# A change to a kernel

A Trainium2 kernel in Tile for eight cores. Each change is traced through the code before it is run; then its result is given, and at the end why.

## The inputs

From the reference program:

~~~python
kernel_name = 'mk_recurrent_d1_jaxref_r8_056844'
~~~

The reference program's inputs, by name, type and shape, before any split over the cores:

~~~text
L0_attn_x: bfloat16 [1, 2048, 128]
L0_attn_Wq: bfloat16 [128, 1024]
L0_attn_Wk: bfloat16 [128, 1024]
L0_attn_Wv: bfloat16 [128, 1024]
L0_attn_Wo: bfloat16 [1024, 128]
L0_attn_W_feat: bfloat16 [64, 128]
L0_ffn_Wr1: bfloat16 [128, 32]
L0_ffn_br1: bfloat16 [32]
L0_ffn_Wr2: bfloat16 [32, 8]
L0_ffn_br2: bfloat16 [8]
L0_ffn_Ws1: bfloat16 [128, 512]
L0_ffn_bs1: bfloat16 [512]
L0_ffn_Ws2: bfloat16 [512, 128]
L0_ffn_bs2: bfloat16 [128]
L0_ffn_We1: bfloat16 [8, 128, 512]
L0_ffn_be1: bfloat16 [8, 512]
L0_ffn_We2: bfloat16 [8, 512, 128]
L0_ffn_be2: bfloat16 [8, 128]
~~~

## The kernel

This version passes the check below.

~~~python
import ml_dtypes
import numpy as np
import concourse.bass as bass
import concourse.tile as tile
from concourse import mybir
F32 = mybir.dt.float32
BF16 = mybir.dt.bfloat16
ACT = mybir.ActivationFunctionType
ALU = mybir.AluOpType
AX = mybir.AxisListType
C8 = ("core_a", "core_b", "hbm")
def input_shard_spec():
    return {
        "L0_attn_x": (None, C8, None),
        "L0_attn_Wq": (None, C8),
        "L0_attn_Wk": (None, C8),
        "L0_attn_Wv": (None, C8),
    }
SCHEDULE = """
R0.b0 K0.b1 LX.A R0c.V K1.b2 K0c.V Q0.b0 K1c.V R1.b1 V0.b2 K0s.V A0 R1c.V V0c.V Q0c.V B0 R2.b2 R2c.V
K2.b1 V1.b0 K1s.G Ra.V A0x.A K2c.V B0x.A Q1.b2 H0 Q0s.G Rb.V Q1c.V V1c.V A1 C0 H0e.A P2.G Q3.b1 Rx.A
Rc.V K3.b2 A1x.A Q3c.V Q1s.G Q3s.G V3.b0 H1 B1 C0x.A Rd.V K3c.V H1e.A C1 H2 Re.V K3s.G S00.b2 B1x.A
Q2.b1 V3c.V Rf.V H2e.V C1x.A V2.b0 H3 S00m.V V2c.V H3e.A C3 K2s.G Ry.A Q2c.V C3x.A Rg.V B3 H4 S11.b2
H4e.V S01.b1 Q2s.V S01m.V S10.b0 H5 S10m.V S11m.V Rh.V A2 B3x.A C2 H5e.A H6 H6e.V Y01.b1 Y01d.V
Y10.b0 P6.G A2x.A S31.b2 Ri.V C2x.A Y10d.V H7 Y01r.V Rj.V Y10r.V S31m.V H7e.A Y01u.V A3 A3x.A Y10u.V
B2 H8 P5.G Y11.b2 H8e.V Y00.b1 R3.b0 Y11d.V Y11r.V Y00d.V B2x.A H9 H9e.A P4.G P1.G Y11u.V Y00r.V F1
S30.b2 H10 R3c.V Y00u.V F5 H10e.V LS.A S20.b1 H11 S30m.V P7.G H11e.A P3.G G8.b0 S20m.V F1x.A G8a.V
G0.b2 H12 T0.b1 G0a.V S21.b0 F7 H12e.A F5x.A H13 G1.b2 T0c.V Y20.b1 H13e.A S21m.V H14 G1a.V F3 F7x.A
Y20d.V Y20r.V H14e.A Y21.b0 Y20u.V F3x.A Y30.b2 Y21d.V Y30d.V F2 Y21r.V Y31.b1 F6 Y30r.V Y21u.V
T2.b0 Y30u.V Y31d.V F2x.A Y31r.V T1.b2 Y31u.V T1c.V F4 T3.b1 T2c.A G3.b0 T3c.A XX G2.b2 G7.b1 G3a.V
G2a.V G7a.V F6x.A G5.b0 F4x.A G6.b2 G5a.V G6a.V G4.b1 G4a.V W0.b0 g0.A g1.A W1.b2 m0.V m1.V a0.V
END.V
"""
class InOrder:
    def __init__(self, tc, eng):
        self.tc, self.eng = tc, eng
    def __getattr__(self, name):
        fn = getattr(self.eng, name)
        def call(*args, **kwargs):
            return self.tc.keep_in_program_order(fn(*args, **kwargs))
        return call
def kernel(tc, ins, outs):
    nc = tc.nc
    pe, act_e, dve, pool = (InOrder(tc, e) for e in (nc.tensor, nc.scalar, nc.vector, nc.gpsimd))
    out = outs[0]
    x_in = ins["L0_attn_x"]
    groups = [list(range(8))]
    HD, NF, P, D = 64, 128, 128, 128
    V1 = HD + 1
    NC = 16
    zrow = nc.inline_tensor(np.zeros((1, 9, 512), ml_dtypes.bfloat16), name="zero_row")
    with tc.sbuf_pool(name="const", bufs=1) as cp, \
         tc.sbuf_pool(name="work", bufs=1) as wp, \
         tc.psum_pool(name="psum", bufs=1) as pp:
        def big(name="big"):
            return pp.tile([P, 2, 512], F32, name=name, tag="big", bufs=2)
        def small(shape, dt=F32, tag="b0"):
            return pp.tile(shape, dt, name=tag, tag=tag, bufs=1)
        xt = cp.tile([P, 2, D], BF16, name="xt")
        wq = cp.tile([P, P], BF16, name="wq")
        wk = cp.tile([P, P], BF16, name="wk")
        wv = cp.tile([P, P], BF16, name="wv")
        wf = cp.tile([P, NF], BF16, name="wf")
        w1 = cp.tile([P, 9, 512], BF16, name="w1")
        wl = cp.tile([P, 9, 512], BF16, name="wl")
        w1f = cp.tile([P, 9, 512], BF16, name="w1f")
        w2 = cp.tile([P, 9, 4, D], BF16, name="w2")
        wr1 = cp.tile([P, 32], BF16, name="wr1")
        br1b = cp.tile([32, 1], BF16, name="br1b")
        wr2b = cp.tile([33, 8], BF16, name="wr2b")
        b2 = cp.tile([9, D], BF16, name="b2")
        wo = cp.tile([P, 8, D], BF16, name="wo")
        We1 = ins["L0_ffn_We1"].rearrange("e c i -> c e i")
        We2 = ins["L0_ffn_We2"].rearrange("e (p j) c -> p e j c", j=4)
        def bcast(ap2d):
            return ap2d.broadcast_to([P] + list(ap2d.shape[1:]))
        Ws1 = ins["L0_ffn_Ws1"].rearrange("c (o i) -> c o i", o=1)
        def load_w1(eng, lo, hi):
            src = Ws1 if lo == 8 else We1[:, lo:hi, :]
            eng.dma_start(out=w1[1:P, lo:hi, :], in_=src[1:P])
            eng.dma_start(out=wl[1:P, lo:hi, :], in_=src[0:1].broadcast_to([P - 1, hi - lo, 512]))
        nc.sync.dma_start(out=xt[:], in_=x_in[0].rearrange("(p t) d -> p t d", t=2))
        load_w1(nc.scalar, 8, 9)
        nc.sync.dma_start(out=wl[0:1, :, :], in_=zrow[:, :, :])
        nc.sync.dma_start(out=w1[0:1, 8, :], in_=ins["L0_ffn_bs1"].rearrange("(o i) -> o i", o=1))
        nc.sync.dma_start(out=w1[0:1, 0:8, :], in_=ins["L0_ffn_be1"].rearrange("(o e) i -> o e i", o=1))
        load_w1(nc.sync, 0, 1)
        nc.sync.dma_start(out=wk[:], in_=ins["L0_attn_Wk"][:, :])
        nc.sync.dma_start(out=wq[:], in_=ins["L0_attn_Wq"][:, :])
        nc.sync.dma_start(out=wf[0:64, :], in_=ins["L0_attn_W_feat"][:, :])
        nc.sync.dma_start(out=wf[64:128, :], in_=ins["L0_attn_W_feat"][:, :])
        nc.sync.dma_start(out=wv[:], in_=ins["L0_attn_Wv"][:, :])
        nc.sync.dma_start(out=wr1[:], in_=ins["L0_ffn_Wr1"][:, :])
        nc.sync.dma_start(out=wr2b[0:32, :], in_=ins["L0_ffn_Wr2"][:, :])
        nc.sync.dma_start(out=wr2b[32:33, :], in_=ins["L0_ffn_br2"].rearrange("(o e) -> o e", o=1))
        nc.sync.dma_start(out=br1b[:], in_=ins["L0_ffn_br1"].rearrange("(p o) -> p o", o=1))
        nc.sync.dma_start(out=b2[0:8, :], in_=ins["L0_ffn_be2"][:, :])
        nc.sync.dma_start(out=b2[8:9, :], in_=ins["L0_ffn_bs2"].rearrange("(o c) -> o c", o=1))
        nc.sync.dma_start(out=w2[:, 8], in_=ins["L0_ffn_Ws2"].rearrange("(p j) c -> p j c", j=4))
        for lo, hi in ((1, 3), (3, 5), (5, 8)):
            load_w1(nc.sync, lo, hi)
        nc.sync.dma_start(out=w2[:, 0:4], in_=We2[:, 0:4])
        nc.sync.dma_start(out=w2[:, 4:8], in_=We2[:, 4:8])
        nc.sync.dma_start(out=wo[:], in_=ins["L0_attn_Wo"].rearrange("(b p) c -> p b c", p=P))
        zz = cp.tile([P, 512], BF16, name="zz")
        dve.memset(zz[:], 0.0)
        warm = big()
        for i in range(8):
            pe.matmul(warm[:, i % 2, :], zz[:, 0:P], zz[:], start=True, stop=True)
        r1 = wp.tile([33, 256], F32, name="r1")
        wt = wp.tile([P, 2, 9], F32, name="wt")
        wtT = wp.tile([9, 256], BF16, name="wtT")
        epst = cp.tile([P, 1], F32, name="epst")
        dve.memset(epst[:], 1e-5)
        neg = cp.tile([P, NF], BF16, name="neg")
        dve.memset(neg[:], -0.5)
        dve.memset(r1[32:33, :], 1.0)
        dve.memset(wt[:, :, 8:9], 1.0)
        wsc = cp.tile([P, 1], F32, name="wsc")
        act_e.activation(wsc[:], epst[:], ACT.Sqrt)
        ones = cp.tile([P, P], F32, name="ones")
        pool.memset(ones[:], 1.0)
        ident = cp.tile([P, P], BF16, name="ident")
        pool.affine_select(out=ident[:], in_=ones[:], compare_op=ALU.is_equal, fill=0.0,
                                base=0, pattern=[[-1, P]], channel_multiplier=1)
        ident_f = cp.tile([P, P], F32, name="ident_f")
        pool.affine_select(out=ident_f[:], in_=ones[:], compare_op=ALU.is_equal, fill=0.0,
                                base=0, pattern=[[-1, P]], channel_multiplier=1)
        cm = cp.tile([P, 4, P], F32, name="cm")
        for i in range(4):
            pool.affine_select(out=cm[:, i, :], in_=ones[:], compare_op=ALU.is_ge, fill=0.0,
                                    base=0, pattern=[[1, P]], channel_multiplier=-1)
        vaug = wp.tile([P, NC, 2, V1], BF16, name="vaug")
        pool.memset(vaug[:, :, :, HD:V1], 1.0 / NF)
        def fold(e, eng):
            eng.tensor_tensor(out=w1f[:, e, :], in0=w1[:, e, :], in1=wl[:, e, :], op=ALU.subtract)
        fold(8, pool)
        xnT = wp.tile([P, 256], BF16, name="xnT")
        xnF = wp.tile([P, 256], BF16, name="xnF")
        xlT = wp.tile([P, 256], BF16, name="xlT")
        xh = wp.tile([P, 2, D], BF16, name="xh")
        xn = wp.tile([P, 2, D], F32, name="xn")
        xl = wp.tile([P, 2, D], BF16, name="xl")
        st = wp.tile([P, 2, 6], F32, name="st")
        mv = wp.tile([P, 2, 2], F32, name="mv")
        rs = wp.tile([P, 2, 1], F32, name="rs")
        for t in range(2):
            dve.bn_stats(out=st[:, t, :], in_=xt[:, t, :])
            dve.bn_aggr(out=mv[:, t, :], in_=st[:, t, :])
        act_e.activation(rs[:], mv[:, :, 1:2], ACT.Sqrt, bias=epst[:])
        dve.reciprocal(rs[:], rs[:])
        tp = small([P, 2, P], BF16)
        for t in range(2):
            dve.tensor_scalar(out=xh[:, t, :], in0=xt[:, t, :], scalar1=mv[:, t, 0:1], scalar2=rs[:, t, :],
                                    op0=ALU.subtract, op1=ALU.mult)
            pe.transpose(tp[:, t, :], xh[:, t, :], ident[:])
        act_e.copy(xnT[:].rearrange("c (p t) -> c t p", t=2), tp[:])
        dve.tensor_copy(xnF[:], xnT[:])
        dve.memset(xnF[0:1, :], 1.0)
        fold(0, dve)
        XA = [wp.tile([P, 8, P], BF16, name=f"XA{u}") for u in range(2)]
        with tc.collective(replica_groups=groups, shared_outs=[x[:] for x in XA], sems=2) as cc:
            incs = [cc.remote_dma_broadcast_einops(XA[u][:], xnT[:, u * P:(u + 1) * P], remote_sem=cc.sems[u], repeat="R p f -> S p R f") for u in range(2)]
            for u in range(2):
                cc.wait_inc(cc.sems[u], incs[u], acquire=[XA[u][:]])
        for t in range(2):
            dve.tensor_scalar(out=xn[:, t, :], in0=xt[:, t, :], scalar1=mv[:, t, 0:1], scalar2=rs[:, t, :],
                                    op0=ALU.subtract, op1=ALU.mult)
        dve.tensor_tensor(out=xl[:], in0=xn[:], in1=xh[:], op=ALU.subtract)
        br1f = cp.tile([32, 1], F32, name="br1f")
        pool.tensor_copy(br1f[:], br1b[:])
        wr2f = cp.tile([33, 8], F32, name="wr2f")
        pool.tensor_copy(wr2f[:], wr2b[:])
        facc = wp.tile([P, 2, D], F32, name="facc")
        acts = {}
        tiles = {}
        def ffn1(e):
            ps = tiles["F", e] = big()
            psv = ps[:].rearrange("p a (b n) -> p (a b) n", b=2)
            for j in range(4):
                pe.matmul(psv[:, j, :], w1f[:, e, :].rearrange("p (m j) -> p j m", j=4)[:, j, :], xnF[:], start=True, stop=True)
        def ffn1_act(e):
            ps = tiles.pop(("F", e))
            act = acts[e] = wp.tile([P, 4, 256], BF16, name=f"act{e}")
            act_e.activation(act[:], ps[:].rearrange("p a (b n) -> p (a b) n", b=2), ACT.Silu)
        def ffn2(e, bank):
            act = acts[e]
            po = tiles["G", e] = small([P, 2, D], tag=bank)
            for t in range(2):
                if e == 8:
                    pe.matmul(po[:, t, :], wtT[:, t * P:(t + 1) * P], b2[:], start=True, stop=False)
                for j in range(4):
                    pe.matmul(po[:, t, :], act[:, j, t::2], w2[:, e, j, :], start=(e != 8 and j == 0), stop=(j == 3))
        def ffn2_acc(e):
            po = tiles.pop(("G", e))
            if e == 8:
                dve.tensor_copy(facc[:], po[:])
                return
            for t in range(2):
                dve.scalar_tensor_tensor(out=facc[:, t, :], in0=po[:, t, :], scalar=wt[:, t, e:e + 1], in1=facc[:, t, :], op0=ALU.mult, op1=ALU.add)
        warm = small([P, 256], tag="b1")
        for i in range(6):
            pe.matmul(warm[:], xnT[:, 0:P], xnT[:], start=True, stop=True)
        for e in (8, 0):
            ffn1(e)
            ffn1_act(e)
        def rt(nm, n=8):
            return wp.tile([P, 2, n], F32, name=nm)
        L, m8, dd, ex, pg, ge, us = (rt(n) for n in ("L", "m8", "dd", "ex", "pg", "ge", "us"))
        sm, ss = rt("sm", 1), rt("ss", 1)
        b8 = [P, 2, 8]
        def router(step, bank):
            def pst(shape, dt=F32):
                tiles["R"] = small(shape, dt, tag=bank)
                return tiles["R"]
            if step == "0":
                ps = pst([P, 2, P], BF16)
                for t in range(2):
                    pe.transpose(ps[:, t, :], xl[:, t, :], ident[:])
            elif step == "0c":
                dve.tensor_copy(xlT[:].rearrange("c (p t) -> c t p", t=2), tiles["R"][:])
            elif step == "1":
                ps = pst([32, 256])
                pe.matmul(ps[:], wr1[:], xnT[:], start=True, stop=False)
                pe.matmul(ps[:], wr1[:], xlT[:], start=False, stop=True)
            elif step == "1c":
                dve.tensor_scalar(out=r1[0:32, :], in0=tiles["R"][:], scalar1=br1f[:], scalar2=0.0, op0=ALU.add, op1=ALU.max)
            elif step == "2":
                lg = pst([P, 2, 8])
                for t in range(2):
                    pe.matmul(lg[:, t, :], r1[:, t::2], wr2f[:], start=True, stop=True)
            elif step == "2c":
                dve.tensor_copy(L[:], tiles["R"][:])
            elif step == "a":
                for t in range(2):
                    dve.max(out=m8[:, t, :], in_=L[:, t, :])
            elif step == "b":
                dve.tensor_tensor(out=dd[:], in0=L[:], in1=m8[:, :, 0:1].broadcast_to(b8), op=ALU.subtract)
                dve.tensor_tensor(out=ge[:], in0=L[:], in1=m8[:, :, 1:2].broadcast_to(b8), op=ALU.is_ge)
            elif step == "x":
                act_e.activation(ex[:], dd[:], ACT.Exp)
            elif step == "c":
                dve.reduce_sum(sm[:], ex[:], axis=AX.X)
            elif step == "d":
                dve.reciprocal(sm[:], sm[:])
            elif step == "e":
                dve.tensor_tensor(out=pg[:], in0=ex[:], in1=sm[:].broadcast_to(b8), op=ALU.mult)
            elif step == "f":
                dve.tensor_tensor(out=pg[:], in0=pg[:], in1=sm[:].broadcast_to(b8), op=ALU.subtract)
            elif step == "y":
                act_e.activation(us[:], pg[:], ACT.Exp, scale=0.5)
            elif step == "g":
                dve.tensor_tensor(out=us[:], in0=us[:], in1=ge[:], op=ALU.mult)
            elif step == "h":
                dve.reduce_sum(ss[:], us[:], axis=AX.X)
            elif step == "i":
                dve.reciprocal(ss[:], ss[:])
            elif step == "j":
                dve.tensor_tensor(out=wt[:, :, 0:8], in0=us[:], in1=ss[:].broadcast_to(b8), op=ALU.mult)
            elif step == "3":
                ps = pst([9, 256])
                for t in range(2):
                    pe.transpose(ps[:, t * P:(t + 1) * P], wt[:, t, :], ident_f[:])
            elif step == "3c":
                dve.tensor_copy(wtT[:], tiles["R"][:])
        def tokens(g):
            return XA[g % 2][:].rearrange("c r s -> c (r s)")[:, (g // 2) * 512:(g // 2 + 1) * 512]
        def chunk(g, i):
            return 8 * (g // 2) + 2 * i + g % 2
        G4 = 4
        kb = wp.tile([P, G4, 512], BF16, name="kb")
        ks = wp.tile([P, G4, 512], BF16, name="ks")
        qb = wp.tile([P, G4, 512], BF16, name="qb")
        qs = wp.tile([P, G4, 512], BF16, name="qs")
        kp = wp.tile([P, G4, 2, 4, NF], BF16, name="kp")
        kpT = wp.tile([P, G4, 2, 512], BF16, name="kpT")
        qpT = wp.tile([P, G4, 2, 512], BF16, name="qpT")
        sc = wp.tile([P, NC, 2, P], BF16, name="sc")
        Pf = wp.tile([P, NC, 2, V1], BF16, name="Pf")
        yb = wp.tile([P, NC, 2, HD], BF16, name="yb")
        YT = wp.tile([P, 8, 256], BF16, name="YT")
        pS = pp.tile([P, 2, V1], F32, name="pS")
        R = [slice(0, 64), slice(64, 128)]
        dn = wp.tile([P, NC, 2, 1], F32, name="dn")
        yall = wp.tile([P, 8, 256], BF16, name="yall")
        gs = wp.tile([P, 2, D], F32, name="gs")
        res = wp.tile([P, 2, D], BF16, name="res")
        pr = wp.tile([P, 2, D], F32, name="pr")
        engines = {"A": act_e, "V": dve, "G": pool}
        def copy(eng, dst, src, scale=None):
            if eng == "A":
                act_e.copy(dst, src) if scale is None else act_e.mul(dst, src, scale)
            elif scale is None:
                engines[eng].tensor_copy(dst, src)
            else:
                engines[eng].tensor_scalar(out=dst, in0=src, scalar1=scale, scalar2=None, op0=ALU.mult)
        def proj(kind, G, what, arg):
            w, b, s = {"K": (wk, kb, ks), "Q": (wq, qb, qs)}[kind]
            if what == "":
                ps = tiles[kind, G] = small([P, 512], tag=arg)
                pe.matmul(ps[:], w[:], tokens(G), start=True, stop=True)
            elif what == "c":
                copy(arg, b[:, G, :], tiles.pop((kind, G))[:])
            else:
                engines[arg].tensor_tensor(out=s[:, G, :], in0=b[:, G, :], in1=b[:, G, :], op=ALU.mult)
        def vproj(G, what, arg):
            if what == "":
                ps = tiles["V", G] = small([P, 4, P], tag=arg)
                for i in range(4):
                    pe.matmul(ps[:, i, :], tokens(G)[:, i * P:(i + 1) * P], wv[:], start=True, stop=True)
            else:
                ps = tiles.pop(("V", G))
                copy(arg, vaug[:, 4 * G:4 * G + 4, :, 0:HD], ps[:].rearrange("p i (a e) -> p i a e", a=2), 1.0 / NF)
        def feat_k(G, what):
            if what == "":
                ps = tiles["A", G] = big()
                psv = ps[:].rearrange("p a (i f) -> p a i f", i=4)
                for i in range(4):
                    tk = slice(i * P, (i + 1) * P)
                    for a in range(2):
                        pe.matmul(psv[:, a, i, :], kb[R[a], G, tk], wf[R[a], :], start=True, stop=False)
                    for a in range(2):
                        pe.matmul(psv[:, a, i, :], ks[R[a], G, tk], neg[R[a], :], start=False, stop=True)
            else:
                act_e.activation(kp[:, G], tiles.pop(("A", G))[:].rearrange("p a (i f) -> p a i f", i=4), ACT.Exp)
        def feat_T(kind, G, what):
            b, s, f = {"B": (kb, ks, kpT), "C": (qb, qs, qpT)}[kind]
            if what == "":
                ps = tiles[kind, G] = big()
                for a in range(2):
                    pe.matmul(ps[:, a, :], wf[R[a], :], b[R[a], G, :], start=True, stop=False)
                for a in range(2):
                    pe.matmul(ps[:, a, :], neg[R[a], :], s[R[a], G, :], start=False, stop=True)
            else:
                act_e.activation(f[:, G], tiles.pop((kind, G))[:], ACT.Exp)
        def scores(G, h, what, arg):
            if what == "":
                ps = tiles["S", G, h] = small([P, 2, 2, P], tag=arg)
                for i in range(2):
                    tk = slice((2 * h + i) * P, (2 * h + i + 1) * P)
                    for a in range(2):
                        pe.matmul(ps[:, i, a, :], kpT[:, G, a, tk], qpT[:, G, a, tk], start=True, stop=True)
            else:
                c = 4 * G + 2 * h
                ps = tiles.pop(("S", G, h))
                dve.tensor_tensor(out=sc[:, c:c + 2], in0=ps[:], in1=cm[:].rearrange("p (i a) k -> p i a k", i=2), op=ALU.mult)
        def chain(c, what, arg):
            if what == "":
                g, i = 2 * (c // 8) + c % 2, c % 8 // 2
                for a in range(2):
                    pe.matmul(pS[:, a, :], kp[:, g, a, i, :], vaug[:, 4 * g + i, a, :], start=(c == 0 and a == 0), stop=True, skip_group_check=True)
            else:
                copy(arg, Pf[:, c + 1], pS[:])
        def yout(G, h, what, arg):
            c0 = 4 * G + 2 * h
            d = dn[:, c0:c0 + 2]
            if what == "":
                ps = tiles["Y", G, h] = small([P, 2, 2, V1], tag=arg)
                for i in range(2):
                    c, q = chunk(G, 2 * h + i), c0 + i
                    tk = slice((2 * h + i) * P, (2 * h + i + 1) * P)
                    for a in range(2):
                        pe.matmul(ps[:, i, a, :], sc[:, q, a, :], vaug[:, q, a, :], start=True, stop=(c == 0))
                        if c > 0:
                            pe.matmul(ps[:, i, a, :], qpT[:, G, a, tk], Pf[:, c, a, :], start=False, stop=True)
            elif what == "d":
                dve.tensor_scalar(out=d, in0=tiles["Y", G, h][:, :, :, HD:V1], scalar1=1e-6, scalar2=None, op0=ALU.add)
            elif what == "r":
                dve.reciprocal(d, d)
            else:
                ps = tiles.pop(("Y", G, h))
                dve.tensor_tensor(out=yb[:, c0:c0 + 2], in0=ps[:, :, :, 0:HD], in1=d.broadcast_to([P, 2, 2, HD]), op=ALU.mult)
        def ytr(G, what, arg):
            if what == "":
                ps = tiles["T", G] = small([P, 4, P], BF16, tag=arg)
                for i in range(4):
                    pe.transpose(ps[:, i, :], yb[:, 4 * G + i].rearrange("p a e -> p (a e)"), ident[:])
            else:
                v, u = G // 2, G % 2
                copy(arg, YT[:, 4 * v:4 * v + 4, u * P:(u + 1) * P], tiles.pop(("T", G))[:])
        def exchange():
            with tc.collective(replica_groups=groups, shared_outs=[yall[:]], sems=1) as cc:
                (recv,) = cc.sems
                inc = cc.remote_dma_broadcast_einops(yall[:], YT[:], remote_sem=recv, rearrange="R P S F -> S P R F")
                cc.wait_inc(recv, inc, acquire=[yall[:]])
        def wout(t, bank):
            pw = tiles["W", t] = small([P, D], tag=bank)
            for hp in range(8):
                pe.matmul(pw[:], yall[:, hp, t::2], wo[:, hp, :], start=(hp == 0), stop=(hp == 7))
        def finish(step, t):
            if step == "g":
                act_e.activation(gs[:, t, :], facc[:, t, :], ACT.Silu)
            elif step == "m":
                dve.tensor_tensor(out=pr[:, t, :], in0=tiles["W", t][:], in1=gs[:, t, :], op=ALU.mult)
            else:
                dve.tensor_tensor(out=res[:, t, :], in0=pr[:, t, :], in1=xt[:, t, :], op=ALU.add)
        for token in SCHEDULE.split():
            name, _, arg = token.partition(".")
            k, rest = name[0], name[1:]
            if name == "XX":
                exchange()
            elif k == "W":
                wout(int(rest), arg)
            elif k in "gma" and rest in ("0", "1"):
                finish(k, int(rest))
            elif k == "L":
                act_e.activation(wsc[:], epst[:], ACT.Exp if rest == "X" else ACT.Silu)
            elif name == "END":
                finish("a", 1)
            elif k in "KQ":
                proj(k, int(rest[0]), rest[1:], arg)
            elif k == "V":
                vproj(int(rest[0]), rest[1:], arg)
            elif k == "A":
                feat_k(int(rest[0]), rest[1:])
            elif k in "BC":
                feat_T(k, int(rest[0]), rest[1:])
            elif k == "S":
                scores(int(rest[0]), int(rest[1]), rest[2:], arg)
            elif k == "H":
                chain(int(rest.rstrip("e")), "e" if rest.endswith("e") else "", arg)
            elif k == "Y":
                yout(int(rest[0]), int(rest[1]), rest[2:], arg)
            elif k == "T":
                ytr(int(rest[0]), rest[1:], arg)
            elif k == "R":
                router(rest, arg)
            elif k == "P":
                fold(int(rest), pool)
            elif k == "F":
                ffn1_act(int(rest[0])) if rest.endswith("x") else ffn1(int(rest))
            elif k == "G":
                ffn2_acc(int(rest[0])) if rest.endswith("a") else ffn2(int(rest), arg)
        every = wp.tile([P, 8, 2 * D], BF16, name="every")
        with tc.collective(replica_groups=groups, shared_outs=[every[:]], sems=1) as cc:
            (recv,) = cc.sems
            inc = cc.remote_dma_broadcast_einops(every[:], res[:].rearrange("p t d -> p (t d)"), remote_sem=recv, repeat="R p f -> S p R f")
            cc.wait_inc(recv, inc, acquire=[every[:]])
        nc.sync.dma_start(out=out[0].rearrange("(r p t) d -> p r (t d)", r=8, t=2), in_=every[:])
~~~

## The check

Each version is built for the chip and then run in the instruction-level simulator with its race detector on. The run must end, and the outputs must be finite and agree with the reference within bounds. A version can fail by a data race, a semaphore race, a deadlock, NaN or inf, wrong values, a read of memory that it has not written, or a refusal by the build. The simulator fills memory that was never written with NaN and refuses most reads of bytes that still belong to an earlier tile. Tile gives a tile its slot at its first write; tiles of one tag take their slots in the order in which the code first writes them, while other ready work may be reordered; a deadlock over slots is found when the kernel is built.

## Change 1, to the kernel above

~~~diff
--- before.py
+++ after.py
@@ -17,19 +17,19 @@
         "L0_attn_Wv": (None, C8),
     }
 SCHEDULE = """
-R0.b0 K0.b1 LX.A R0c.V K1.b2 K0c.V Q0.b0 K1c.V R1.b1 V0.b2 K0s.V A0 R1c.V V0c.V Q0c.V B0 R2.b2 R2c.V
-K2.b1 V1.b0 K1s.G Ra.V A0x.A K2c.V B0x.A Q1.b2 H0 Q0s.G Rb.V Q1c.V V1c.V A1 C0 H0e.A P2.G Q3.b1 Rx.A
-Rc.V K3.b2 A1x.A Q3c.V Q1s.G Q3s.G V3.b0 H1 B1 C0x.A Rd.V K3c.V H1e.A C1 H2 Re.V K3s.G S00.b2 B1x.A
-Q2.b1 V3c.V Rf.V H2e.V C1x.A V2.b0 H3 S00m.V V2c.V H3e.A C3 K2s.G Ry.A Q2c.V C3x.A Rg.V B3 H4 S11.b2
-H4e.V S01.b1 Q2s.V S01m.V S10.b0 H5 S10m.V S11m.V Rh.V A2 B3x.A C2 H5e.A H6 H6e.V Y01.b1 Y01d.V
-Y10.b0 P6.G A2x.A S31.b2 Ri.V C2x.A Y10d.V H7 Y01r.V Rj.V Y10r.V S31m.V H7e.A Y01u.V A3 A3x.A Y10u.V
-B2 H8 P5.G Y11.b2 H8e.V Y00.b1 R3.b0 Y11d.V Y11r.V Y00d.V B2x.A H9 H9e.A P4.G P1.G Y11u.V Y00r.V F1
-S30.b2 H10 R3c.V Y00u.V F5 H10e.V LS.A S20.b1 H11 S30m.V P7.G H11e.A P3.G G8.b0 S20m.V F1x.A G8a.V
-G0.b2 H12 T0.b1 G0a.V S21.b0 F7 H12e.A F5x.A H13 G1.b2 T0c.V Y20.b1 H13e.A S21m.V H14 G1a.V F3 F7x.A
-Y20d.V Y20r.V H14e.A Y21.b0 Y20u.V F3x.A Y30.b2 Y21d.V Y30d.V F2 Y21r.V Y31.b1 F6 Y30r.V Y21u.V
-T2.b0 Y30u.V Y31d.V F2x.A Y31r.V T1.b2 Y31u.V T1c.V F4 T3.b1 T2c.A G3.b0 T3c.A XX G2.b2 G7.b1 G3a.V
-G2a.V G7a.V F6x.A G5.b0 F4x.A G6.b2 G5a.V G6a.V G4.b1 G4a.V W0.b0 g0.A g1.A W1.b2 m0.V m1.V a0.V
-END.V
+K0.b0 Q0.b1 Q0c.A K1.b2 K0c.V K0s.V Q0s.G BR.G K1c.V K1s.G Q1.b0 P0.G LX.A V1.b1 V1c.V B0 B0x.A A0
+Q1c.V R0.b2 Q3.b1 A0x.A R0c.V Q1s.V V0.b0 R1.b2 A1 V0c.V R1c.V C0 Q3c.A R2.b2 A1x.A Q3s.V R2c.V H0
+H0e.V C0x.A Ra.V K2.b1 K3.b0 P2.G Q2.b2 H1 K3c.A B1 K2c.V B1x.A H1e.V Q2c.V K3s.V C1 Rb.V H2 V3.b2
+H2e.V K2s.G V3c.V C1x.A S01.b1 Rx.A S00.b0 H3 A2 B2 H3e.A P3.G S00m.V Rc.V H4 Y00.b2 S01m.V A2x.A
+S10.b0 V2.b1 Rd.V Q2s.G H4e.V Y00d.V Re.V B2x.A Y00r.V Rf.V P4.G H5 H5e.A C2 A3 S10m.V P1.G Y00u.V
+V2c.V H6 H6e.V S11.b2 Ry.A Y01.b0 C2x.A H7 A3x.A H7e.A S21.b1 Rg.V S11m.V Rh.V Y01d.V C3 P6.G Y11.b2
+Ri.V Y01r.V S21m.V C3x.A Y11d.V Rj.V H8 P7.G Y11r.V Y11u.V B3 Y10.b1 Y01u.V H8e.A B3x.A S20.b2 H9
+Y10d.V R3.b0 F2 H9e.A Y10r.V H10 S20m.V S30.b2 R3c.V Y10u.V LS.A S31.b0 Y20.b1 S30m.V S31m.V H10e.A
+Y20d.V F6 H11 F2x.A H11e.V T0.b2 T0c.V Y30.b0 P5.G Y30d.V Y30r.V F6x.A H12 F3 G8.b2 F3x.A H12e.V H13
+Y20r.V F5 Y30u.V F5x.A H13e.V G8a.V H14 Y20u.V Y21.b0 Y21d.V H14e.V T1.b2 F7 T1c.A Y21r.V Y31.b1
+Y21u.V Y31d.V F7x.A F4 Y31r.V G3.b2 Y31u.V T2.b0 G3a.V T3.b1 F0 T2c.V G7.b2 F4x.A G7a.V T3c.A F1
+F0x.A G5.b1 G5a.V G6.b2 G6a.V G2.b0 XX G4.b1 G2a.V G4a.V G0.b2 G0a.V F1x.A G1.b0 G1a.V g0.A W0.b1
+g1.A W1.b2 m0.V m1.V a0.V END.V
 """
 class InOrder:
     def __init__(self, tc, eng):
@@ -57,6 +57,7 @@
         def small(shape, dt=F32, tag="b0"):
             return pp.tile(shape, dt, name=tag, tag=tag, bufs=1)
         xt = cp.tile([P, 2, D], BF16, name="xt")
+        xs = [cp.tile([P, D], BF16, name=f"xs{t}") for t in range(2)]
         wq = cp.tile([P, P], BF16, name="wq")
         wk = cp.tile([P, P], BF16, name="wk")
         wv = cp.tile([P, P], BF16, name="wv")
@@ -79,21 +80,22 @@
             src = Ws1 if lo == 8 else We1[:, lo:hi, :]
             eng.dma_start(out=w1[1:P, lo:hi, :], in_=src[1:P])
             eng.dma_start(out=wl[1:P, lo:hi, :], in_=src[0:1].broadcast_to([P - 1, hi - lo, 512]))
-        nc.sync.dma_start(out=xt[:], in_=x_in[0].rearrange("(p t) d -> p t d", t=2))
-        load_w1(nc.scalar, 8, 9)
-        nc.sync.dma_start(out=wl[0:1, :, :], in_=zrow[:, :, :])
+        nc.sync.dma_start(out=xs[0][:], in_=x_in[0, 0:P, :])
+        nc.scalar.dma_start(out=xs[1][:], in_=x_in[0, P:2 * P, :])
+        load_w1(nc.sync, 8, 9)
         nc.sync.dma_start(out=w1[0:1, 8, :], in_=ins["L0_ffn_bs1"].rearrange("(o i) -> o i", o=1))
+        nc.sync.dma_start(out=wk[:], in_=ins["L0_attn_Wk"][:, :])
+        nc.sync.dma_start(out=wf[0:64, :], in_=ins["L0_attn_W_feat"][:, :])
+        nc.sync.dma_start(out=wf[64:128, :], in_=ins["L0_attn_W_feat"][:, :])
+        nc.sync.dma_start(out=wq[:], in_=ins["L0_attn_Wq"][:, :])
+        nc.sync.dma_start(out=wv[:], in_=ins["L0_attn_Wv"][:, :])
+        nc.sync.dma_start(out=wr1[:], in_=ins["L0_ffn_Wr1"][:, :])
+        nc.sync.dma_start(out=br1b[:], in_=ins["L0_ffn_br1"].rearrange("(p o) -> p o", o=1))
+        nc.sync.dma_start(out=wr2b[0:32, :], in_=ins["L0_ffn_Wr2"][:, :])
+        nc.sync.dma_start(out=wr2b[32:33, :], in_=ins["L0_ffn_br2"].rearrange("(o e) -> o e", o=1))
+        nc.sync.dma_start(out=wl[0:1, 0:8, :], in_=zrow[:, 0:8, :])
         nc.sync.dma_start(out=w1[0:1, 0:8, :], in_=ins["L0_ffn_be1"].rearrange("(o e) i -> o e i", o=1))
         load_w1(nc.sync, 0, 1)
-        nc.sync.dma_start(out=wk[:], in_=ins["L0_attn_Wk"][:, :])
-        nc.sync.dma_start(out=wq[:], in_=ins["L0_attn_Wq"][:, :])
-        nc.sync.dma_start(out=wf[0:64, :], in_=ins["L0_attn_W_feat"][:, :])
-        nc.sync.dma_start(out=wf[64:128, :], in_=ins["L0_attn_W_feat"][:, :])
-        nc.sync.dma_start(out=wv[:], in_=ins["L0_attn_Wv"][:, :])
-        nc.sync.dma_start(out=wr1[:], in_=ins["L0_ffn_Wr1"][:, :])
-        nc.sync.dma_start(out=wr2b[0:32, :], in_=ins["L0_ffn_Wr2"][:, :])
-        nc.sync.dma_start(out=wr2b[32:33, :], in_=ins["L0_ffn_br2"].rearrange("(o e) -> o e", o=1))
-        nc.sync.dma_start(out=br1b[:], in_=ins["L0_ffn_br1"].rearrange("(p o) -> p o", o=1))
         nc.sync.dma_start(out=b2[0:8, :], in_=ins["L0_ffn_be2"][:, :])
         nc.sync.dma_start(out=b2[8:9, :], in_=ins["L0_ffn_bs2"].rearrange("(o c) -> o c", o=1))
         nc.sync.dma_start(out=w2[:, 8], in_=ins["L0_ffn_Ws2"].rearrange("(p j) c -> p j c", j=4))
@@ -101,11 +103,12 @@
             load_w1(nc.sync, lo, hi)
         nc.sync.dma_start(out=w2[:, 0:4], in_=We2[:, 0:4])
         nc.sync.dma_start(out=w2[:, 4:8], in_=We2[:, 4:8])
+        nc.sync.dma_start(out=xt[:], in_=x_in[0].rearrange("(p t) d -> p t d", t=2))
         nc.sync.dma_start(out=wo[:], in_=ins["L0_attn_Wo"].rearrange("(b p) c -> p b c", p=P))
         zz = cp.tile([P, 512], BF16, name="zz")
         dve.memset(zz[:], 0.0)
         warm = big()
-        for i in range(8):
+        for i in range(6):
             pe.matmul(warm[:, i % 2, :], zz[:, 0:P], zz[:], start=True, stop=True)
         r1 = wp.tile([33, 256], F32, name="r1")
         wt = wp.tile([P, 2, 9], F32, name="wt")
@@ -117,7 +120,12 @@
         dve.memset(r1[32:33, :], 1.0)
         dve.memset(wt[:, :, 8:9], 1.0)
         wsc = cp.tile([P, 1], F32, name="wsc")
-        act_e.activation(wsc[:], epst[:], ACT.Sqrt)
+        act_e.activation(wsc[:], epst[:], ACT.Silu)
+        row = cp.tile([P, 2], F32, name="row")
+        dve.memset(row[:, 0:1], 1.0)
+        dve.memset(row[0:1, 0:1], 0.0)
+        dve.memset(row[:, 1:2], 0.0)
+        dve.memset(row[0:1, 1:2], 1.0)
         ones = cp.tile([P, P], F32, name="ones")
         pool.memset(ones[:], 1.0)
         ident = cp.tile([P, P], BF16, name="ident")
@@ -134,43 +142,45 @@
         pool.memset(vaug[:, :, :, HD:V1], 1.0 / NF)
         def fold(e, eng):
             eng.tensor_tensor(out=w1f[:, e, :], in0=w1[:, e, :], in1=wl[:, e, :], op=ALU.subtract)
-        fold(8, pool)
+        pool.memset(wl[0:1, 8, :], 0.0)
+        mhalf = cp.tile([P, 1], F32, name="mhalf")
+        pool.memset(mhalf[:], -0.5)
         xnT = wp.tile([P, 256], BF16, name="xnT")
         xnF = wp.tile([P, 256], BF16, name="xnF")
         xlT = wp.tile([P, 256], BF16, name="xlT")
-        xh = wp.tile([P, 2, D], BF16, name="xh")
-        xn = wp.tile([P, 2, D], F32, name="xn")
         xl = wp.tile([P, 2, D], BF16, name="xl")
-        st = wp.tile([P, 2, 6], F32, name="st")
-        mv = wp.tile([P, 2, 2], F32, name="mv")
-        rs = wp.tile([P, 2, 1], F32, name="rs")
+        tps = []
+        lns = []
         for t in range(2):
-            dve.bn_stats(out=st[:, t, :], in_=xt[:, t, :])
-            dve.bn_aggr(out=mv[:, t, :], in_=st[:, t, :])
-        act_e.activation(rs[:], mv[:, :, 1:2], ACT.Sqrt, bias=epst[:])
-        dve.reciprocal(rs[:], rs[:])
-        tp = small([P, 2, P], BF16)
+            xh = wp.tile([P, D], BF16, name=f"xh{t}")
+            st = wp.tile([P, 6], F32, name=f"st{t}")
+            mv = wp.tile([P, 2], F32, name=f"mv{t}")
+            rs = wp.tile([P, 1], F32, name=f"rs{t}")
+            lns.append((xh, st, mv, rs))
+        for t, (xh, st, mv, rs) in enumerate(lns):
+            dve.bn_stats(out=st[:], in_=xs[t][:])
+            dve.bn_aggr(out=mv[:], in_=st[:])
+            pool.tensor_scalar(out=rs[:], in0=mv[:, 1:2], scalar1=1e-5, scalar2=None, op0=ALU.add)
+            pool.tensor_tensor(out=rs[:], in0=rs[:], in1=mhalf[:], op=ALU.pow)
+        for t, (xh, st, mv, rs) in enumerate(lns):
+            dve.tensor_scalar(out=xh[:], in0=xs[t][:], scalar1=mv[:, 0:1], scalar2=rs[:], op0=ALU.subtract, op1=ALU.mult)
+            tps.append(small([P, P], BF16, tag=f"b{t}"))
+            pe.transpose(tps[t][:], xh[:], ident[:])
+            act_e.copy(xnT[:, t * P:(t + 1) * P], tps[t][:])
         for t in range(2):
-            dve.tensor_scalar(out=xh[:, t, :], in0=xt[:, t, :], scalar1=mv[:, t, 0:1], scalar2=rs[:, t, :],
-                                    op0=ALU.subtract, op1=ALU.mult)
-            pe.transpose(tp[:, t, :], xh[:, t, :], ident[:])
-        act_e.copy(xnT[:].rearrange("c (p t) -> c t p", t=2), tp[:])
-        dve.tensor_copy(xnF[:], xnT[:])
-        dve.memset(xnF[0:1, :], 1.0)
-        fold(0, dve)
+            act_e.activation(xnF[:, t * P:(t + 1) * P], tps[t][:], ACT.Identity, scale=row[:, 0:1], bias=row[:, 1:2])
+        fold(8, dve)
         XA = [wp.tile([P, 8, P], BF16, name=f"XA{u}") for u in range(2)]
         with tc.collective(replica_groups=groups, shared_outs=[x[:] for x in XA], sems=2) as cc:
             incs = [cc.remote_dma_broadcast_einops(XA[u][:], xnT[:, u * P:(u + 1) * P], remote_sem=cc.sems[u], repeat="R p f -> S p R f") for u in range(2)]
             for u in range(2):
                 cc.wait_inc(cc.sems[u], incs[u], acquire=[XA[u][:]])
-        for t in range(2):
-            dve.tensor_scalar(out=xn[:, t, :], in0=xt[:, t, :], scalar1=mv[:, t, 0:1], scalar2=rs[:, t, :],
-                                    op0=ALU.subtract, op1=ALU.mult)
-        dve.tensor_tensor(out=xl[:], in0=xn[:], in1=xh[:], op=ALU.subtract)
+        for t, (xh, st, mv, rs) in enumerate(lns):
+            xn = wp.tile([P, D], F32, name=f"xn{t}")
+            dve.tensor_scalar(out=xn[:], in0=xs[t][:], scalar1=mv[:, 0:1], scalar2=rs[:], op0=ALU.subtract, op1=ALU.mult)
+            dve.tensor_tensor(out=xl[:, t, :], in0=xn[:], in1=xh[:], op=ALU.subtract)
         br1f = cp.tile([32, 1], F32, name="br1f")
-        pool.tensor_copy(br1f[:], br1b[:])
         wr2f = cp.tile([33, 8], F32, name="wr2f")
-        pool.tensor_copy(wr2f[:], wr2b[:])
         facc = wp.tile([P, 2, D], F32, name="facc")
         acts = {}
         tiles = {}
@@ -198,12 +208,11 @@
                 return
             for t in range(2):
                 dve.scalar_tensor_tensor(out=facc[:, t, :], in0=po[:, t, :], scalar=wt[:, t, e:e + 1], in1=facc[:, t, :], op0=ALU.mult, op1=ALU.add)
-        warm = small([P, 256], tag="b1")
+        warm = small([P, 256], tag="b2")
         for i in range(6):
-            pe.matmul(warm[:], xnT[:, 0:P], xnT[:], start=True, stop=True)
-        for e in (8, 0):
-            ffn1(e)
-            ffn1_act(e)
+            pe.matmul(warm[:, 0:P], xnT[:, 0:P], xnT[:, 0:P], start=True, stop=True)
+        ffn1(8)
+        ffn1_act(8)
         def rt(nm, n=8):
             return wp.tile([P, 2, n], F32, name=nm)
         L, m8, dd, ex, pg, ge, us = (rt(n) for n in ("L", "m8", "dd", "ex", "pg", "ge", "us"))
@@ -218,7 +227,7 @@
                 for t in range(2):
                     pe.transpose(ps[:, t, :], xl[:, t, :], ident[:])
             elif step == "0c":
-                dve.tensor_copy(xlT[:].rearrange("c (p t) -> c t p", t=2), tiles["R"][:])
+                dve.tensor_copy(xlT[:].rearrange("c (t p) -> c t p", t=2), tiles["R"][:])
             elif step == "1":
                 ps = pst([32, 256])
                 pe.matmul(ps[:], wr1[:], xnT[:], start=True, stop=False)
@@ -407,6 +416,9 @@
                 act_e.activation(wsc[:], epst[:], ACT.Exp if rest == "X" else ACT.Silu)
             elif name == "END":
                 finish("a", 1)
+            elif name == "BR":
+                pool.tensor_copy(br1f[:], br1b[:])
+                pool.tensor_copy(wr2f[:], wr2b[:])
             elif k in "KQ":
                 proj(k, int(rest[0]), rest[1:], arg)
             elif k == "V":
~~~

### Trace

1. The diff, hunk by hunk.
- SCHEDULE is replaced. It reorders work on tags b0, b1, b2 (one slot each), on "big" (two slots) and on pS.
- New tiles `xs[0]`, `xs[1]`, each [128,128] BF16. `xt` is loaded late. The constant DMAs are reordered, and `zrow` now fills only `wl[0:1, 0:8]`.
- The warm-up loop runs 6 matmuls, the table preload is Silu, and `row` [128,2] is new.
- `wl[0:1, 8]` is zeroed by Pool, and `mhalf` is new.
- The layer norm is split by half: `tps[t]` on tags b0/b1, `rs` by Pool pow, `xnF` by an Identity activation. `fold(8)` moves to DVE and `fold(0)` into the schedule as `P0.G`.
- The second warm tile moves to b2. Only `ffn1(8)` runs early; expert 0 goes to `F0`, `F0x`.
- `0c` writes `(t p)` instead of `(p t)`. Token `BR` now does the two Pool copies.

2. Do the token columns still agree? Before, `xt[p,t]` was token 2p+t and went to column 2p+t. Now `xs[t][p]` is token 128t+p and goes to column `t * P + p`. Column n holds token n in both. `xlT` uses `"c (t p) -> c t p"` from `xl[:, t, :]`, the same map. Later readers (`r1[:, t::2]`, `act[:, j, t::2]`, `yall[:, hp, t::2]`) pick token 2p+t, and `xt` keeps `(p t)` for the residual. The two layouts meet consistently.

3. Is every byte of `wl` and `w1` written before `fold`? For e=8: `load_w1(nc.sync, 8, 9)` gives partitions 1-127 of both, bs1 gives `w1[0:1, 8]`, and `pool.memset(wl[0:1, 8, :], 0.0)` gives the last row. That memset precedes `fold(8, dve)` in code and starts at partition 0. For e<8, zrow slots 0:8 and be1 give row 0, and the four loads (0,1), (1,3), (3,5), (5,8) cover the rest. The DMA and memset rows are disjoint, and Tile tracks the dependencies.

4. `rs`: Pool adds 1e-5 to `mv[:, 1:2]`, then raises it to `mhalf` = -0.5, both [128,1] fp32 in SBUF. The result is 1/sqrt(var+eps), with a positive base, so no NaN. Neither op touches PSUM. Could the second Pool op read stale bytes? Tile tracks this dependency on `rs` too and adds the wait; besides, each core here reads only the partitions it wrote itself, whereas the hazard the Trainium skill describes on its GPSIMD page concerns partitions that a different core wrote. Whether Pool takes a two-tensor pow is not stated by the Trainium skill; this remains the one unproved operand.

5. `xnF` = Identity(scale·in + bias). Row 0 has scale 0 and bias 1, giving 1 because the input is finite. Other rows have scale 1 and bias 0, an exact copy. The four memsets fill all of `row`: each full column first, then partition 0, in DVE program order. The Trainium skill says ScalarE takes [128,1] pointer scale and bias and reads any dtype from PSUM, so the bf16 `tps[t]` input is legal. Transpose outputs are bf16 from bf16 `xh`, unit step and even length.

6. Tag lifetimes before the schedule. `tps[0]` (b0) and `tps[1]` (b1) are last read by the Identity calls, before `K0.b0` and `Q0.b1` write. `warm` on b2 is never read and its six matmuls precede `K1.b2`. The first big `warm`, then F8, precede B0 and A0, and F8 is read by `ffn1_act(8)` first.

7. b0 through the schedule: K0 (K0c), Q1 (Q1c), V0 (V0c), K3 (K3c.A), S00 (S00m), S10 (S10m), Y01 (Y01u), R3 (R3c), S31 (S31m), Y30 (Y30u), Y21 (Y21u), T2 (T2c), G2 (G2a), G1. Each bracketed reader stands before the next allocation. The tight spot is `R3c.V ... S31.b0`, which is in order.

8. b1: Q0, V1, Q3 (Q3c.A), K2 (K2c), S01 (S01m), V2 (V2c), S21 (S21m), Y10 (Y10u), Y20 (Y20u), Y31 (Y31u), T3 (T3c.A), G5 (G5a), G4 (G4a), W0. b2: K1, R0, R1, R2, Q2 (Q2c), V3 (V3c), Y00 (Y00u), S11 (S11m), Y11 (Y11u), S20 (S20m), S30 (S30m), T0, G8 (G8a), T1 (T1c.A), G3 (G3a), G7, G6, G0 (G0a), W1. No allocation precedes its predecessor's last reader.

9. big, at most two open: B0/A0, A1/C0, B1/C1, A2/B2, C2/A3, C3/B3, F2/F6, F3, F5, F7, then F4/F0, then F1 after F4x. F3 is issued after `F6x.A`; A3 and C2 come after B2x and A2x. Since the listed order itself satisfies every slot and every engine queue follows it, no slot cycle appears.

10. Is data ready per token? A0 follows K0s; C0 follows `Q0c.A`, `Q0s.V`; A1 follows K1s.G; C1 follows Q1s; C2 follows Q2s.G; A3 and B3 follow K3s. H0 needs A0x and V0c, both ahead; H1 needs A1x, V1c; H8 needs A2x, V2c; H9 needs A3x, V3c. Each `He` stands between its H and the next H, so pS is copied before it is overwritten.

11. Y reads of Pf: Y00 chunks 0, 2 need H1e; Y01 chunks 4, 6 need H3e, H5e; Y11 chunks 5, 7 need H4e, H6e; Y10 chunks 1, 3 need H0e, H2e; Y20 chunks 8, 10 need H7e, H9e; Y30 chunks 9, 11 need H8e, H10e; Y21 chunks 12, 14 need H11e, H13e; Y31 chunks 13, 15 need H12e, H14e. All precede. Each has its S-mask (S10m before Y10, S31m before Y31).

12. Router: BR precedes `R1c.V` and R2, so `br1f` and `wr2f` are written. a, b, x, c, d, e, f, y, g, h, i, j run in order; Rj precedes R3, and R3c precedes G8. Does "BR" fall into `k in "BC"`? The `name == "BR"` branch comes earlier, which settles it.

13. FFN: folds P0, P2, P3, P4, P1, P6, P7, P5 all occur, each before its F. G accumulations 8, 3, 7, 5, 6, 2, 4, 0, 1 are all nine, with G8a first (it initialises `facc`), and g0 after G1a. Each act exists: F0x before G0, F1x before G1. T0c to T3c precede XX, and W0 follows it.

14. Space: `xs` adds 512 B per partition and the LN tiles are about the same. PSUM keeps 4 + 3 + 1 = 8 banks.

15. Weighing: no ordering, slot or layout fault was found. The riskiest new access is the Identity read of `tps[t]` from b0/b1, closed by its place ahead of `K0.b0` and `Q0.b1`. The remaining doubt is the build's acceptance of Pool pow. The forecast is a pass.

Verdict before the run: it passes the check (chance of passing: 88 in 100).

### Result

The version passed the check.

## Why change 1 passed

A near version deadlocked:

~~~text
concourse.bass_interp.DeadlockException: Deadlock detected!
Tile big_618 (needed by I-619, InstMatmult from kernel.py::40) is waiting for a slot of tag 'big' (without tag= or offset=, a tile's tag is its name) of pool 'psum' (bufs=2); all of that tag's slots are held by big_599, big_604.
If the tiles on a line above must be live at the same time, raise bufs= for their tag or give some of them another tag.
Core 0, ins I-620, InstMatmult from kernel.py::40 deadlocked waiting for instruction I-619, InstMatmult from kernel.py::40 to start in instruction I-620
[cut]
~~~

From that version to this one:

~~~diff
--- before.py
+++ after.py
@@ -18,17 +18,17 @@
     }
 SCHEDULE = """
-K0.b1 LX.A K1.b2 R0.b0 R0c.V BR.G P0.G K0c.V Q0.b0 K1c.V R1.b1 V0.b2 K0s.V A0 R1c.V V0c.V Q0c.V B0 R2.b2 R2c.V
-K2.b1 V1.b0 K1s.G Ra.V A0x.A K2c.V B0x.A Q1.b2 H0 Q0s.G Rb.V Q1c.V V1c.V A1 C0 H0e.A P2.G Q3.b1 Rx.A
-Rc.V K3.b2 A1x.A Q3c.V Q1s.G Q3s.G V3.b0 H1 B1 C0x.A Rd.V K3c.V H1e.A C1 H2 Re.V K3s.G S00.b2 B1x.A
-Q2.b1 V3c.V Rf.V H2e.V C1x.A V2.b0 H3 S00m.V V2c.V H3e.A C3 K2s.G Ry.A Q2c.V C3x.A Rg.V B3 H4 S11.b2
-H4e.V S01.b1 Q2s.V S01m.V S10.b0 H5 S10m.V S11m.V Rh.V A2 B3x.A C2 H5e.A H6 H6e.V Y01.b1 Y01d.V
-Y10.b0 P6.G A2x.A S31.b2 Ri.V C2x.A Y10d.V H7 Y01r.V Rj.V Y10r.V S31m.V H7e.A Y01u.V A3 A3x.A Y10u.V
-B2 H8 P5.G Y11.b2 H8e.V Y00.b1 R3.b0 Y11d.V Y11r.V Y00d.V B2x.A H9 H9e.A P4.G P1.G Y11u.V Y00r.V F0 F1
-S30.b2 H10 R3c.V Y00u.V F5 H10e.V LS.A S20.b1 H11 S30m.V P7.G H11e.A P3.G G8.b0 S20m.V F0x.A F1x.A G8a.V
-G0.b2 H12 T0.b1 G0a.V S21.b0 F7 H12e.A F5x.A H13 G1.b2 T0c.V Y20.b1 H13e.A S21m.V H14 G1a.V F3 F7x.A
-Y20d.V Y20r.V H14e.A Y21.b0 Y20u.V F3x.A Y30.b2 Y21d.V Y30d.V F2 Y21r.V Y31.b1 F6 Y30r.V Y21u.V
-T2.b0 Y30u.V Y31d.V F2x.A Y31r.V T1.b2 Y31u.V T1c.V F4 T3.b1 T2c.A G3.b0 T3c.A XX G2.b2 G7.b1 G3a.V
-G2a.V G7a.V F6x.A G5.b0 F4x.A G6.b2 G5a.V G6a.V G4.b1 G4a.V W0.b0 g0.A g1.A W1.b2 m0.V m1.V a0.V
-END.V
+K0.b0 Q0.b1 Q0c.A K1.b2 K0c.V K0s.V Q0s.G BR.G K1c.V K1s.G Q1.b0 P0.G LX.A V1.b1 V1c.V B0 B0x.A A0
+Q1c.V R0.b2 Q3.b1 A0x.A R0c.V Q1s.V V0.b0 R1.b2 A1 V0c.V R1c.V C0 Q3c.A R2.b2 A1x.A Q3s.V R2c.V H0
+H0e.V C0x.A Ra.V K2.b1 K3.b0 P2.G Q2.b2 H1 K3c.A B1 K2c.V B1x.A H1e.V Q2c.V K3s.V C1 Rb.V H2 V3.b2
+H2e.V K2s.G V3c.V C1x.A S01.b1 Rx.A S00.b0 H3 A2 B2 H3e.A P3.G S00m.V Rc.V H4 Y00.b2 S01m.V A2x.A
+S10.b0 V2.b1 Rd.V Q2s.G H4e.V Y00d.V Re.V B2x.A Y00r.V Rf.V P4.G H5 H5e.A C2 A3 S10m.V P1.G Y00u.V
+V2c.V H6 H6e.V S11.b2 Ry.A Y01.b0 C2x.A H7 A3x.A H7e.A S21.b1 Rg.V S11m.V Rh.V Y01d.V C3 P6.G Y11.b2
+Ri.V Y01r.V S21m.V C3x.A Y11d.V Rj.V H8 P7.G Y11r.V Y11u.V B3 Y10.b1 Y01u.V H8e.A B3x.A S20.b2 H9
+Y10d.V R3.b0 F2 H9e.A Y10r.V H10 S20m.V S30.b2 R3c.V Y10u.V LS.A S31.b0 Y20.b1 S30m.V S31m.V H10e.A
+Y20d.V F6 H11 F2x.A H11e.V T0.b2 T0c.V Y30.b0 P5.G Y30d.V Y30r.V F6x.A H12 F3 G8.b2 F3x.A H12e.V H13
+Y20r.V F5 Y30u.V F5x.A H13e.V G8a.V H14 Y20u.V Y21.b0 Y21d.V H14e.V T1.b2 F7 T1c.A Y21r.V Y31.b1
+Y21u.V Y31d.V F7x.A F4 Y31r.V G3.b2 Y31u.V T2.b0 G3a.V T3.b1 F0 T2c.V G7.b2 F4x.A G7a.V T3c.A F1
+F0x.A G5.b1 G5a.V G6.b2 G6a.V G2.b0 XX G4.b1 G2a.V G4a.V G0.b2 G0a.V F1x.A G1.b0 G1a.V g0.A W0.b1
+g1.A W1.b2 m0.V m1.V a0.V END.V
 """
 class InOrder:
~~~

The place most easily broken is tag "big", which has `bufs=2`. Every engine runs SCHEDULE's order in the calls that `keep_in_program_order` wraps (code rule), and a tile takes its slot at its first write, here a matmul (checker rule).

The near version lists `F0 F1`, then `S30.b2 H10 R3c.V Y00u.V F5`. `F0x.A F1x.A` stand after `H11e.A`, and H11 stands after F5. B2x has already read B2, so F0 and F1 hold both slots. F5's matmul waits for F0x or F1x on ScalarE. Those wait behind `H11e.A`, which needs H11 on TensorE, behind F5. The cycle closes.

The message shows this shape: big_618 waits while big_599 and big_604 hold the slots. No token is named, but the numbers, which tiles and instructions share (big_618, then I-619), fit F0, F1 and F5: from big_599 to big_604 are F0's tile and four matmuls, and from big_604 to big_618 are F1's five, S30's five, H10's two, R3c and Y00u, fourteen in all.

The passing version separates them. `F4x.A` stands before `F1`, so F1 takes F4's slot while F0 still holds the other. `F7x.A` precedes F4, `F5x.A` precedes F7, and F3 follows `F6x.A`. In the attention part `A2x.A` and `B2x.A` precede `C2 A3`. Every third big tile is thus listed after the reader that frees a slot, so the listed order is itself a valid execution order for the slots.

The trace in hindsight. Step 9 decided it: "the listed order itself satisfies every slot and every engine queue follows it" is the true reason, and the near version fails exactly that test. Its groups are not all overlaps: "B0/A0", "B1/C1" and "C3/B3" stand under "at most two open", a bound that holds, but `B0x.A` precedes A0, `B1x.A` precedes C1 and `C3x.A` precedes B3, so in the list each of these is open alone; F0 with F1 is the overlap it does not pair. The conclusion stands. Step 10 misquotes a token: the schedule has `Q0s.G`, on Pool, not `Q0s.V`; it still precedes C0, so the step's order holds. The b0, b1 and b2 lists (14, 14 and 19 tiles), the chunk-to-copy pairs and the eight banks recount correctly. The result settles step 4's open doubt: the build accepts Pool's two-tensor `pow`, and the simulator's values are within bounds. That pass says nothing about the chip.

To carry over. When a hand-written schedule for in-order engines is rewritten, walk each tag with its slot count: if before every new tile its slot's last reader is already listed, including everything queued ahead of that reader on its own engine, the listed order is itself a valid execution order for the slots.
